# A change to a kernel

A Trainium2 kernel in Tile for eight cores. Each change is traced through the code before it is run; then its result is given, and at the end why.

## The inputs

From the reference program:

~~~python
kernel_name = 'mk_xattn_ffn_d1_seqx_r4_da4cec'
~~~

The reference program's inputs, by name, type and shape, before any split over the cores:

~~~text
x: bfloat16 [16, 100, 256]
ctx_1024: bfloat16 [16, 361, 256]
L0_xattn_Wq: bfloat16 [256, 256]
L0_xattn_bq: bfloat16 [256]
L0_xattn_Wk: bfloat16 [256, 256]
L0_xattn_bk: bfloat16 [256]
L0_xattn_Wv: bfloat16 [256, 256]
L0_xattn_bv: bfloat16 [256]
L0_xattn_Wo: bfloat16 [256, 256]
L0_xattn_bo: bfloat16 [256]
L0_ffn_gate_w: bfloat16 [32, 256]
L0_ffn_gate_bias: bfloat16 [32]
L0_ffn_w_gate: bfloat16 [32, 128, 256]
L0_ffn_w_up: bfloat16 [32, 128, 256]
L0_ffn_w_down: bfloat16 [32, 256, 128]
L0_ffn_sh_gate: bfloat16 [256, 256]
L0_ffn_sh_up: bfloat16 [256, 256]
L0_ffn_sh_down: bfloat16 [256, 256]
~~~

## The kernel

This version passes the check below.

~~~python
import concourse.bass as bass
import concourse.tile as tile
from concourse import mybir
from concourse.libnrt import get_dma_mask_from_physical, logical_to_physical_core_id
F32 = mybir.dt.float32
BF = mybir.dt.bfloat16
FH = mybir.dt.float16
ACT = mybir.ActivationFunctionType
ALU = mybir.AluOpType
AX = mybir.AxisListType
ALL = [list(range(8))]
ENG = mybir.EngineType
NEG = -1e30
T = 100
NE = 4
def input_shard_spec():
    eight = ("core_a", "core_b", "hbm")
    return {
        "x": (eight, None, None),
        "ctx_1024": (eight, None, None),
        "L0_ffn_w_gate": (eight, None, None),
        "L0_ffn_w_up": (eight, None, None),
        "L0_ffn_w_down": (eight, None, None),
    }
def kernel(tc, ins, outs):
    nc = tc.nc
    out = outs[0]
    V, S, G, PE, SP = nc.vector, nc.scalar, nc.gpsimd, nc.tensor, nc.sync
    with tc.tile_pool(name="cst", bufs=1) as cst, \
            tc.tile_pool(name="wk", bufs=2) as wk, \
            tc.tile_pool(name="ex", bufs=9) as exp_, \
            tc.tile_pool(name="psA", bufs=4, space=bass.MemoryType.PSUM) as psA, \
            tc.tile_pool(name="psB", bufs=2, space=bass.MemoryType.PSUM) as psB, \
            tc.tile_pool(name="psY", bufs=2, space=bass.MemoryType.PSUM) as psY, \
            tc.manual_schedule(engines={ENG.PE, ENG.DVE, ENG.Activation, ENG.Pool, ENG.SP}):
        def bank(pool, dt=F32):
            return pool.tile([128, 512 if dt == F32 else 1024], dt, name="bank")
        steps = []
        def at(t, fn, *args):
            steps.append((t, len(steps), fn, args))
        def load(eng, name, shape, src):
            t = cst.tile(shape, BF, name=name)
            eng.dma_start(out=t[:], in_=src)
            return t
        W = {n: ins["L0_" + n] for n in ("xattn_Wq", "xattn_Wk", "xattn_Wv", "xattn_Wo", "xattn_bq", "xattn_bk",
                                         "xattn_bv", "xattn_bo", "ffn_gate_w", "ffn_gate_bias", "ffn_w_gate",
                                         "ffn_w_up", "ffn_w_down", "ffn_sh_gate", "ffn_sh_up", "ffn_sh_down")}
        bqk = cst.tile([128, 2, 2], BF, name="bqk")
        xt = load(SP, "xt", [T, 2, 256], ins["x"][:, :, :].rearrange("b t d -> t b d"))
        cx = load(S, "cx", [T, 2, 256], ins["ctx_1024"][:, 0:T, :].rearrange("b t d -> t b d"))
        wkk = load(SP, "wkk", [128, 2, 256], W["xattn_Wk"][:, :].rearrange("(c p) n -> p c n", p=128))
        wng = load(S, "wng", [128, NE, 256], W["ffn_w_gate"][:, :, :].rearrange("e i h -> i e h"))
        G.dma_start(out=bqk[:, :, 0], in_=W["xattn_bq"][:].rearrange("(c p) -> p c", p=128))
        G.dma_start(out=bqk[:, :, 1], in_=W["xattn_bk"][:].rearrange("(c p) -> p c", p=128))
        wnu = load(SP, "wnu", [128, NE, 256], W["ffn_w_up"][:, :, :].rearrange("e i h -> i e h"))
        wnd = load(SP, "wnd", [128, NE, 2, 128], W["ffn_w_down"][:, :, :].rearrange("e (p c) i -> p e c i", c=2))
        wq = load(SP, "wq", [128, 2, 256], W["xattn_Wq"][:, :].rearrange("(c p) n -> p c n", p=128))
        wv = load(SP, "wv", [128, 2, 256], W["xattn_Wv"][:, :].rearrange("(c p) n -> p c n", p=128))
        bvb = load(SP, "bvb", [T, 256], W["xattn_bv"][:].unsqueeze(0).to_broadcast([T, 256]))
        wo = load(SP, "wo", [128, 2, 256], W["xattn_Wo"][:, :].rearrange("(c p) n -> p c n", p=128))
        bob = load(SP, "bob", [T, 256], W["xattn_bo"][:].unsqueeze(0).to_broadcast([T, 256]))
        gwn = load(SP, "gwn", [32, 256], W["ffn_gate_w"][:, :])
        gbb = load(SP, "gbb", [T, 32], W["ffn_gate_bias"][:].unsqueeze(0).to_broadcast([T, 32]))
        sng = load(SP, "sng", [128, 2, 256], W["ffn_sh_gate"][:, :].rearrange("(s i) h -> i s h", i=128))
        snu = load(SP, "snu", [128, 2, 256], W["ffn_sh_up"][:, :].rearrange("(s i) h -> i s h", i=128))
        snd = load(SP, "snd", [128, 2, 256], W["ffn_sh_down"][:, :].rearrange("(p c) i -> p c i", c=2))
        idf = cst.tile([128, 128], F32, name="idf")
        V.memset(idf[:], 0.0)
        mkq = cst.tile([T, T], BF, name="mkq")
        V.memset(mkq[:], 0.0)
        mkk = cst.tile([T, T], BF, name="mkk")
        V.memset(mkk[:], 0.0)
        half = cst.tile([T, 2], F32, name="half")
        V.memset(half[:], -0.5)
        warm = cst.tile([T, 2], F32, name="warm")
        S.activation(out=warm[:], in_=half[:], func=ACT.Exp)
        G.affine_select(out=idf[:], in_=idf[:], compare_op=ALU.not_equal, fill=1.0, base=0,
                        pattern=[[-1, 128]], channel_multiplier=1)
        G.affine_select(out=mkq[:], in_=mkq[:], compare_op=ALU.is_ge, fill=NEG, base=0,
                        pattern=[[-1, T]], channel_multiplier=1)
        G.affine_select(out=mkk[:], in_=mkk[:], compare_op=ALU.is_ge, fill=NEG, base=0,
                        pattern=[[1, T]], channel_multiplier=-1)
        one = cst.tile([128, 2], F32, name="one")
        V.memset(one[:, 0:1], 0.0)
        V.memset(one[:, 1:2], 1.0)
        for j in range(4):
            V.memset(one[32 * j:32 * j + 16, 0:1], 1.0)
            V.memset(one[32 * j:32 * j + 16, 1:2], 0.0)
        oneq = cst.tile([128, 2], F32, name="oneq")
        V.tensor_scalar(out=oneq[:], in0=one[:], scalar1=0.25, scalar2=None, op0=ALU.mult)
        mst = [cst.tile([T, 2, 272], FH, name=f"mst{b}") for b in range(2)]
        cmb = [cst.tile([T, 128], FH, name=f"cmb{b}") for b in range(2)]
        gsp = [cst.tile([T, 12], F32, name=f"gsp{b}") for b in range(2)]
        tog = [cst.tile([T, 8], F32, name=f"tog{b}") for b in range(2)]
        V.memset(mst[0][:], 0.0)
        idb = cst.tile([128, 128], BF, name="idb")
        V.tensor_copy(out=idb[:], in_=idf[:])
        idh = cst.tile([128, 128], FH, name="idh")
        V.tensor_copy(out=idh[:], in_=idf[:])
        va = cst.tile([T, 2, 16, 17], FH, name="va")
        bkf = cst.tile([128, 2, 2], F32, name="bkf")
        bqp = cst.tile([128, 2, 2], F32, name="bqp")
        def more_constants():
            G.memset(va[:, :, :, 16:17], 1.0)
            G.memset(mst[1][:], 0.0)
            for b in range(2):
                G.memset(cmb[b][:], 0.0)
                G.memset(gsp[b][:], -1e30)
        def biases():
            for p in range(2):
                G.tensor_scalar(out=bkf[:, :, p], in0=bqk[:, :, 1], scalar1=1.0, scalar2=one[:, p:p + 1],
                                op0=ALU.add, op1=ALU.mult)
            G.tensor_scalar(out=bkf[:], in0=bkf[:], scalar1=-1.0, scalar2=None, op0=ALU.add)
            for p in range(2):
                G.tensor_scalar(out=bqp[:, :, p], in0=bqk[:, :, 0], scalar1=oneq[:, p:p + 1], scalar2=None,
                                op0=ALU.mult)
        def normalise(t, dst, src):
            st = wk.tile([T, 6], F32, name="st")
            mv = wk.tile([T, 2], F32, name="mv")
            ve = wk.tile([T, 1], F32, name="ve")
            rs = wk.tile([T, 1], F32, name="rs")
            at(t, lambda: V.bn_stats(out=st[:], in_=src))
            at(t + .40, lambda: V.bn_aggr(out=mv[:], in_=st[:]))
            at(t + .54, lambda: V.tensor_scalar(out=ve[:], in0=mv[:, 1:2], scalar1=1e-5, scalar2=None, op0=ALU.add))
            at(t + .75, lambda: G.tensor_tensor(out=rs[:], in0=ve[:], in1=half[:, 0:1], op=ALU.pow))
            at(t + 1.40, lambda: V.tensor_scalar(out=dst, in0=src, scalar1=mv[:, 0:1], scalar2=rs[:],
                                                 op0=ALU.subtract, op1=ALU.mult))
        xn = cst.tile([T, 2, 256], FH, name="xn")
        xnT = [cst.tile([128, 2, T], FH, name=f"xnT{b}") for b in range(2)]
        qq = [cst.tile([128, 2, 2, T], FH, name=f"qq{b}") for b in range(2)]
        kk = [cst.tile([128, 2, 2, T], FH, name=f"kk{p}") for p in range(2)]
        ctT = cst.tile([128, 2, 200], BF, name="ctT")
        def ctx_transposed():
            ps = bank(psB, BF)
            for c in range(2):
                for b in range(2):
                    PE.transpose(out=ps[:, c * 200 + b * T:c * 200 + (b + 1) * T],
                                 in_=cx[:, b, 128 * c:128 * c + 128], identity=idb[0:T, 0:T])
            S.copy(out=ctT[:].rearrange("p c t -> p (c t)"), in_=ps[:, 0:400])
        def keys():
            ps = bank(psB)
            for m in range(2):
                for c in range(2):
                    PE.matmul(ps[:, 200 * m:200 * m + 200], wkk[:, c, 128 * m:128 * m + 128], ctT[:, c, :],
                              start=c == 0, stop=c == 1)
            for p in range(2):
                for m in range(2):
                    src = ps[:, 200 * m:200 * m + 200]
                    dst = kk[p][:, m].rearrange("p b k -> p (b k)")
                    if p == 0:
                        V.tensor_scalar(out=dst, in0=src, scalar1=one[:, p:p + 1], scalar2=bkf[:, m, p:p + 1],
                                        op0=ALU.mult, op1=ALU.add)
                    else:
                        S.activation(out=dst, in_=src, func=ACT.Identity, scale=one[:, p:p + 1],
                                     bias=bkf[:, m, p:p + 1])
        def x_transposed(b):
            ps = bank(psB, FH)
            for c in range(2):
                PE.transpose(out=ps[:, T * c:T * c + T], in_=xn[:, b, 128 * c:128 * c + 128],
                             identity=idh[0:T, 0:T])
            V.tensor_copy(out=xnT[b][:].rearrange("p c t -> p (c t)"), in_=ps[:, 0:200])
        def queries(b):
            ps = bank(psB)
            for m in range(2):
                for c in range(2):
                    PE.matmul(ps[:, T * m:T * m + T], wq[:, c, 128 * m:128 * m + 128], xnT[b][:, c, :],
                              start=c == 0, stop=c == 1)
            for p in range(2):
                for m in range(2):
                    src = ps[:, T * m:T * m + T]
                    dst = qq[b][:, p, m, :]
                    if p == 0:
                        V.tensor_scalar(out=dst, in0=src, scalar1=oneq[:, p:p + 1], scalar2=bqp[:, m, p:p + 1],
                                        op0=ALU.mult, op1=ALU.add)
                    else:
                        S.activation(out=dst, in_=src, func=ACT.Identity, scale=oneq[:, p:p + 1],
                                     bias=bqp[:, m, p:p + 1])
        mine = [cst.tile([128, 768], BF, name=f"mine{k}") for k in range(NE)]
        wall = [cst.tile([128, 8, 768], BF, name=f"wall{k}") for k in range(NE)]
        wsh = cst.tile([128, 2, 768], BF, name="wsh")
        every = [cst.tile([T, 7, 256], BF, name=f"every{b}") for b in range(2)]
        ob = [cst.tile([T, 256], BF, name=f"ob{b}") for b in range(2)]
        def transpose6(t, dst, g, u, d, eng, gap=(0, 0, 0)):
            box = []
            def pair(n, two):
                if not box:
                    box.append(bank(psY, BF))
                for i, src in enumerate(two):
                    PE.transpose(out=box[0][:, 256 * n + 128 * i:256 * n + 128 * i + 128], in_=src, identity=idb[:])
            def copy():
                if eng is S:
                    S.copy(out=dst, in_=box[0][:, 0:768])
                else:
                    V.tensor_copy(out=dst, in_=box[0][:, 0:768])
            at(t + gap[0], pair, 0, (g[:, 0:128], g[:, 128:256]))
            at(t + gap[1], pair, 1, (u[:, 0:128], u[:, 128:256]))
            at(t + gap[2], pair, 2, d)
            at(t + gap[2] + .45, copy)
        def send(k):
            cc.remote_dma_broadcast_einops(wall[k][:], mine[k][:], remote_sem=cc.sems[k], repeat="R p f -> S p R f")
        x1 = cst.tile([T, 2, 256], F32, name="x1")
        h32 = cst.tile([T, 2, 256], F32, name="h32")
        hT = cst.tile([128, 2, 2, T], FH, name="hT")
        hTf = cst.tile([128, 2, 2, T], F32, name="hTf")
        xb = cst.tile([T, 2, 256], F32, name="xb")
        gwT = cst.tile([128, 2, 32], F32, name="gwT")
        cT = [cst.tile([128, T], FH, name=f"cT{b}") for b in range(2)]
        mq4 = mkq[:].unsqueeze(1).to_broadcast([T, 4, T])
        mk4 = mkk[:].unsqueeze(1).to_broadcast([T, 4, T])
        def attend(b, t1, t2, t3):
            ps1 = [None] * 4
            ps2 = [None] * 4
            q2 = wk.tile([128, 2, 2, T], FH, name="q2")
            pt = wk.tile([T, 4, 400], FH, name="pt")
            def view(ps):
                return ps[0:T, 0:400].rearrange("q (p c k) -> q p c k", p=2, c=2)
            def masks(ps, j, m4):
                ps[j] = bank(psA)
                PE.matmul(ps[j][0:T, 0:400].rearrange("q (s k) -> q s k", s=4), idb[0:T, 0:T], m4,
                          start=True, stop=False)
            def scores1(p, c):
                for j in range(4):
                    r = slice(32 * j, 32 * j + 32)
                    PE.matmul(view(ps1[j])[:, p, c, :], qq[b][r, p, c, :], kk[p][r, c, b, :],
                              start=False, stop=p == 1 and c == 1)
            def rowmax(j):
                V.tensor_reduce(
                    out=mst[b][:, :, 0:256].rearrange("q p (c x) -> q p c x", c=2)[:, :, :, 32 * j + 16],
                    in_=view(ps1[j]), axis=AX.X, op=ALU.max)
            def maxT():
                pm = bank(psB)
                for p in range(2):
                    for c in range(2):
                        s = 2 * p + c
                        PE.matmul(pm[:, T * s:T * s + T],
                                  mst[b][:, p, 16 * p + 128 * c:16 * p + 128 * c + 128],
                                  idh[0:T, 0:T], start=True, stop=True)
                V.tensor_tensor(out=q2[:].rearrange("x p c q -> x (p c q)"),
                                in0=qq[b][:].rearrange("x p c q -> x (p c q)"), in1=pm[:, 0:400], op=ALU.add)
            def scores2(p, c):
                for j in range(4):
                    r = slice(32 * j, 32 * j + 32)
                    PE.matmul(view(ps2[j])[:, p, c, :], kk[p][r, c, b, :], q2[r, p, c, :],
                              start=False, stop=p == 1 and c == 1)
            def expo(j):
                S.activation(out=pt[:, j, :], in_=ps2[j][0:T, 0:400], func=ACT.Exp)
            for j in range(4):
                at(t1 + .2 * j, masks, ps1, j, mq4)
                at(t1 + 1.3 + .48 * j, rowmax, j)
                at(t2 - .9 + .3 * j, masks, ps2, j, mk4)
                at(t2 + 1.0 + .39 * j, expo, j)
            for p in range(2):
                for c in range(2):
                    at(t1 + .9 + .05 * (2 * p + c), scores1, p, c)
                    at(t2 + .75 + .05 * (2 * p + c), scores2, p, c)
            at(t2, maxT)
            box = {}
            rz = wk.tile([T, 16], F32, name="rz")
            on = wk.tile([T, 256], FH, name="on")
            oT = wk.tile([128, 2, T], FH, name="oT")
            def values(j):
                if j == 0:
                    box["po"] = bank(psB)
                for p in range(2):
                    for c in range(2):
                        s, h = 2 * p + c, 8 * c + 2 * j + p
                        PE.matmul(box["po"][0:T, 17 * h:17 * h + 17], pt[:, j, T * s:T * s + T], va[:, b, h, :],
                                  start=True, stop=True)
            def norm_o():
                pv = box["po"][0:T, 0:272].rearrange("q (h d) -> q h d", d=17)
                V.reciprocal(out=rz[:], in_=pv[:, :, 16])
                V.tensor_tensor(out=on[:].rearrange("q (h d) -> q h d", d=16), in0=pv[:, :, 0:16],
                                in1=rz[:].unsqueeze(2).to_broadcast([T, 16, 16]), op=ALU.mult)
            def oTs():
                ps = bank(psB, FH)
                for c in range(2):
                    PE.transpose(out=ps[:, T * c:T * c + T], in_=on[:, 128 * c:128 * c + 128],
                                 identity=idh[0:T, 0:T])
                V.tensor_copy(out=oT[:].rearrange("p c t -> p (c t)"), in_=ps[:, 0:200])
            def project_o():
                pw = bank(psB)
                for c in range(2):
                    PE.matmul(pw[0:T, 0:256], oT[:, c, :], wo[:, c, :], start=c == 0, stop=c == 1)
                V.tensor_tensor(out=x1[:, b, :], in0=pw[0:T, 0:256], in1=xb[:, b, :], op=ALU.add)
            def hTs():
                ps = bank(psB)
                for c in range(2):
                    PE.transpose(out=ps[:, T * c:T * c + T], in_=h32[:, b, 128 * c:128 * c + 128],
                                 identity=idf[0:T, 0:T])
                S.copy(out=hT[:, b].rearrange("x c t -> x (c t)"), in_=ps[:, 0:200])
                V.tensor_copy(out=hTf[:, b].rearrange("x c t -> x (c t)"), in_=ps[:, 0:200])
            for j in range(4):
                at(t2 + 1.5 + .39 * j, values, j)
            at(t3, norm_o)
            at(t3 + .75, oTs)
            at(t3 + 1.2, project_o)
            normalise(t3 + 1.9, h32[:, b, :], x1[:, b, :])
            at(t3 + 3.7, hTs)
            route(b, t3 + 4.4)
        def project_v(b):
            G.tensor_tensor(out=xb[:, b, :], in0=xt[:, b, :], in1=bob[:], op=ALU.add)
            ps = bank(psB)
            for c in range(2):
                PE.matmul(ps[0:T, 0:256], ctT[:, c, T * b:T * b + T], wv[:, c, :], start=c == 0, stop=c == 1)
            V.tensor_tensor(out=va[:, b, :, 0:16], in0=ps[0:T, 0:256].rearrange("k (h d) -> k h d", d=16),
                            in1=bvb[:].rearrange("k (h d) -> k h d", d=16), op=ALU.add)
        def gate_transposed():
            ps = bank(psB, BF)
            for c in range(2):
                PE.transpose(out=ps[:, 32 * c:32 * c + 32], in_=gwn[:, 128 * c:128 * c + 128],
                             identity=idb[0:32, 0:32])
            V.tensor_copy(out=gwT[:].rearrange("p c e -> p (c e)"), in_=ps[:, 0:64])
        def route(b, t):
            ex = wk.tile([T, 32], F32, name="ex")
            sc = wk.tile([T, 32], F32, name="sc")
            sb = wk.tile([T, 32], F32, name="sb")
            q4 = sb[:].rearrange("t (g m) -> t g m", m=4)
            hl = wk.tile([T, 2, 8, 2], F32, name="hl")
            m1 = wk.tile([T, 2, 8], F32, name="m1")
            m2 = wk.tile([T, 8], F32, name="m2")
            gm = wk.tile([T, 12], F32, name="gm")
            ma = wk.tile([T, 32], F32, name="ma")
            toe = wk.tile([T, 8], F32, name="toe")
            mr = wk.tile([T, 32], F32, name="mr")
            w = wk.tile([T, 32], F32, name="w")
            wsum = wk.tile([T, 1], F32, name="wsum")
            def logits():
                pl = bank(psB)
                for c in range(2):
                    PE.matmul(pl[0:T, 0:32], hTf[:, b, c, :], gwT[:, c, :], start=c == 0, stop=c == 1)
                S.activation(out=ex[:], in_=pl[0:T, 0:32], func=ACT.Exp, scale=-1.0)
            def transposed():
                ps = bank(psB, FH)
                PE.transpose(out=ps[:, 0:T], in_=cmb[b][:], identity=idh[0:T, 0:T])
                V.tensor_copy(out=cT[b][:], in_=ps[:, 0:T])
            at(t, logits)
            chain = (
                lambda: V.tensor_scalar(out=ex[:], in0=ex[:], scalar1=1.0, scalar2=None, op0=ALU.add),
                lambda: V.reciprocal(out=sc[:], in_=ex[:]),
                lambda: V.tensor_tensor(out=sb[:], in0=sc[:], in1=gbb[:], op=ALU.add),
                lambda: V.tensor_tensor(out=hl[:, 0], in0=q4[:, :, 0:2], in1=q4[:, :, 2:4], op=ALU.max),
                lambda: V.tensor_tensor(out=hl[:, 1], in0=q4[:, :, 0:2], in1=q4[:, :, 2:4], op=ALU.min),
                lambda: V.tensor_tensor(out=m1[:], in0=hl[:, :, :, 0], in1=hl[:, :, :, 1], op=ALU.max),
                lambda: V.tensor_tensor(out=m2[:], in0=hl[:, 0, :, 0], in1=hl[:, 0, :, 1], op=ALU.min),
                lambda: V.tensor_tensor(out=m2[:], in0=m2[:], in1=m1[:, 1], op=ALU.max),
                lambda: V.tensor_tensor(out=gsp[b][:, 0:8], in0=m1[:, 0], in1=m2[:], op=ALU.add),
                lambda: V.max(out=tog[b][:], in_=gsp[b][:, 0:8]),
                lambda: V.memset(tog[b][:, 4:8], -1e30),
                lambda: V.match_replace(out=gm[:], in_to_replace=tog[b][:], in_values=gsp[b][:], imm_value=-2e30),
                lambda: V.scalar_tensor_tensor(out=ma[:].rearrange("t (g m) -> t g m", m=4),
                                               in0=gm[:, 0:8].unsqueeze(2).to_broadcast([T, 8, 4]), scalar=-1e29,
                                               in1=q4, op0=ALU.is_le, op1=ALU.mult),
                lambda: V.max(out=toe[:], in_=ma[:]),
                lambda: V.match_replace(out=mr[:], in_to_replace=toe[:], in_values=ma[:], imm_value=-1e30),
                lambda: V.scalar_tensor_tensor(out=w[:], in0=mr[:], scalar=-1e29, in1=sc[:],
                                               op0=ALU.is_le, op1=ALU.mult, accum_out=wsum[:]),
                lambda: V.tensor_scalar(out=wsum[:], in0=wsum[:], scalar1=1e-20, scalar2=None, op0=ALU.add),
                lambda: V.reciprocal(out=wsum[:], in_=wsum[:]),
                lambda: V.tensor_scalar(out=cmb[b][:, 0:32], in0=w[:], scalar1=wsum[:], scalar2=1.25,
                                        op0=ALU.mult, op1=ALU.mult),
            )
            for i, fn in enumerate(chain):
                at(t + .75 + .22 * i, fn)
            at(t + .8 + .22 * len(chain), transposed)
        yy = [None, None]
        a1s = {}
        def weights(n):
            if n == 0:
                return None, [wsh[:, s, :] for s in range(2)]
            k, m = divmod(n - 1, 2)
            rs = range(4 * m, 4 * m + 4)
            return [4 * r + k for r in rs], [wall[k][:, r, :] for r in rs]
        def up(b, n):
            es, wts = weights(n)
            nt = len(wts) * T
            pg = bank(psA)
            pu = bank(psA)
            for o, ps in ((0, pg), (256, pu)):
                for i, w_ in enumerate(wts):
                    for c in range(2):
                        PE.matmul(ps[:, T * i:T * i + T], w_[:, o + 128 * c:o + 128 * c + 128], hT[:, b, c, :],
                                  start=c == 0, stop=c == 1)
            th = exp_.tile([128, 400], FH, name="th")
            S.activation(out=th[:, 0:nt], in_=pg[:, 0:nt], func=ACT.Tanh, scale=0.5)
            us = exp_.tile([128, 400], FH, name="us")
            S.mul(out=us[:, 0:nt], in_=pu[:, 0:nt], mul=0.5 if es is None else 1.0)
            gs = exp_.tile([128, 400], FH, name="gs")
            V.scalar_tensor_tensor(out=gs[:, 0:nt], in0=th[:, 0:nt], scalar=1.0, in1=pg[:, 0:nt],
                                   op0=ALU.add, op1=ALU.mult)
            a1 = exp_.tile([128, 400], FH, name="a1")
            V.tensor_tensor(out=a1[:, 0:nt], in0=gs[:, 0:nt], in1=us[:, 0:nt], op=ALU.mult)
            a1s[b, n] = a1
        def scale(b, n):
            es, wts = weights(n)
            if es is None:
                return
            pc = bank(psB)
            for i, e in enumerate(es):
                PE.matmul(pc[:, T * i:T * i + T], idh[:, e:e + 1].to_broadcast([128, 128]), cT[b][:],
                          start=True, stop=True)
            cs = exp_.tile([128, 400], FH, name="cs")
            S.copy(out=cs[:], in_=pc[:, 0:400])
            act = exp_.tile([128, 400], FH, name="act")
            V.tensor_tensor(out=act[:], in0=a1s[b, n][:], in1=cs[:], op=ALU.mult)
            a1s[b, n] = act
        def down(b, n):
            es, wts = weights(n)
            if n == 0:
                yy[b] = bank(psY)
            act = a1s[b, n]
            for i, w_ in enumerate(wts):
                for c in range(2):
                    PE.matmul(yy[b][:, T * c:T * c + T], w_[:, 512 + 128 * c:512 + 128 * c + 128],
                              act[:, T * i:T * i + T], start=n == 0 and i == 0 and c == 0,
                              stop=n == 8 and i == 3 and c == 1)
        def finish(b):
            yT = wk.tile([128, 2, T], FH, name="yT")
            V.tensor_copy(out=yT[:].rearrange("p c t -> p (c t)"), in_=yy[b][:, 0:200])
            ps = bank(psB, FH)
            for c in range(2):
                PE.transpose(out=ps[0:T, 128 * c:128 * c + 128], in_=yT[:, c, :], identity=idh[:])
            V.tensor_tensor(out=ob[b][:].rearrange("t (h c) -> t c h", c=2),
                            in0=ps[0:T, 0:256].rearrange("t (c h) -> t c h", c=2),
                            in1=x1[:, b, :].rearrange("t (h c) -> t c h", c=2), op=ALU.add)
        ov = out[:, :, :].rearrange("(r b) t h -> t r b h", r=8)
        def gather(b):
            for arm in tc.SwitchCoreId([mybir.EngineType.Pool, mybir.EngineType.SP], n=128):
                rank = arm.logical % 8
                phys = [logical_to_physical_core_id(arm.logical - rank + r) for r in range(8)]
                mask = [get_dma_mask_from_physical(phys[r], phys[0]) for r in range(8)]
                if rank:
                    cc.remote_dma(every[b][:, rank - 1, :], ob[b][:], remote_sem=cc.sems[NE + b],
                                  pid=phys[0] % 8, routing_id=arm.pa.rid, dma_engine_mask=mask[rank])
                else:
                    SP.dma_start(out=ov[:, 0, b, :], in_=ob[b][:])
                    cc.wait_inc(cc.sems[NE + b], sum(bin(m).count("1") for m in mask[1:]), acquire=[every[b][:]])
                    SP.dma_start(out=ov[:, 1:8, b, :], in_=every[b][:])
        normalise(10.9, xn[:, 0, :], xt[:, 0, :])
        normalise(11.25, xn[:, 1, :], xt[:, 1, :])
        at(11.5, ctx_transposed)
        at(11.0, biases)
        at(12.5, more_constants)
        at(12.7, x_transposed, 0)
        at(12.9, keys)
        for k in range(NE):
            transpose6(13.0, mine[k][:], wng[:, k, :], wnu[:, k, :], (wnd[:, k, 0, :], wnd[:, k, 1, :]),
                       S if k % 2 == 0 else V,
                       ((0, .95, 1.9), (.1, 1.0, 2.2), (2.6, 2.7, 2.8), (3.2, 3.3, 3.4))[k])
            at((15.4, 15.7, 16.3, 16.9)[k], send, k)
        at(13.8, queries, 0)
        at(13.9, x_transposed, 1)
        at(15.3, queries, 1)
        at(16.45, project_v, 0)
        at(20.9, project_v, 1)
        for s in range(2):
            transpose6(19.0 + .7 * s, wsh[:, s, :], sng[:, s, :], snu[:, s, :],
                       (snd[:, 0, 128 * s:128 * s + 128], snd[:, 1, 128 * s:128 * s + 128]), S if s == 0 else V)
        at(21.3, gate_transposed)
        attend(0, 14.3, 17.3, 20.2)
        attend(1, 18.5, 21.8, 24.7)
        seq = [(up, 0, 0), (up, 0, 1), (up, 0, 2), (up, 0, 3), (up, 0, 4), (down, 0, 0), (up, 1, 0), (down, 1, 0)]
        for n in range(1, 5):
            seq += [(scale, 0, n), (up, 1, n), (down, 0, n)]
        for n in range(1, 5):
            seq += [(scale, 1, n), (up, 0, n + 4), (down, 1, n)]
        for n in range(5, 9):
            seq += [(scale, 0, n), (up, 1, n), (down, 0, n)]
        seq += [(finish, 0), (gather, 0), (scale, 1, 5), (scale, 1, 6)]
        for n in range(5, 9):
            seq += [(down, 1, n)] + ([(scale, 1, n + 2)] if n < 7 else [])
        seq += [(finish, 1), (gather, 1)]
        cost = {up: .82, scale: .2, down: .41, finish: .2, gather: 0}
        t = 24.0
        for fn, *args in seq:
            at(t, fn, *args)
            t += cost[fn]
        with tc.collective(replica_groups=ALL, shared_outs=[w[:] for w in wall + every], sems=NE + 2) as cc:
            for k, (_, _, fn, args) in enumerate(sorted(steps, key=lambda s: s[:2])):
                fn(*args)
                if fn is send and args[0] == NE - 1:
                    for k in range(NE):
                        cc.wait_inc(cc.sems[k], 16, acquire=[wall[k][:]])
~~~

## The check

Each version is built for the chip and then run in the instruction-level simulator with its race detector on. The run must end, and the outputs must be finite and agree with the reference within bounds. A version can fail by a data race, a semaphore race, a deadlock, NaN or inf, wrong values, a read of memory that it has not written, or a refusal by the build. The simulator fills memory that was never written with NaN and refuses most reads of bytes that still belong to an earlier tile. Tile gives a tile its slot at its first write; tiles of one tag take their slots in the order in which the code first writes them, while other ready work may be reordered; a deadlock over slots is found when the kernel is built.

## Change 1, to the kernel above

~~~diff
--- before.py
+++ after.py
@@ -49,12 +49,12 @@
         xt = load(SP, "xt", [T, 2, 256], ins["x"][:, :, :].rearrange("b t d -> t b d"))
         cx = load(S, "cx", [T, 2, 256], ins["ctx_1024"][:, 0:T, :].rearrange("b t d -> t b d"))
         wkk = load(SP, "wkk", [128, 2, 256], W["xattn_Wk"][:, :].rearrange("(c p) n -> p c n", p=128))
-        wng = load(S, "wng", [128, NE, 256], W["ffn_w_gate"][:, :, :].rearrange("e i h -> i e h"))
-        G.dma_start(out=bqk[:, :, 0], in_=W["xattn_bq"][:].rearrange("(c p) -> p c", p=128))
-        G.dma_start(out=bqk[:, :, 1], in_=W["xattn_bk"][:].rearrange("(c p) -> p c", p=128))
+        S.dma_start(out=bqk[:, :, 1], in_=W["xattn_bk"][:].rearrange("(c p) -> p c", p=128))
+        wq = load(SP, "wq", [128, 2, 256], W["xattn_Wq"][:, :].rearrange("(c p) n -> p c n", p=128))
+        S.dma_start(out=bqk[:, :, 0], in_=W["xattn_bq"][:].rearrange("(c p) -> p c", p=128))
+        wng = load(SP, "wng", [128, NE, 256], W["ffn_w_gate"][:, :, :].rearrange("e i h -> i e h"))
         wnu = load(SP, "wnu", [128, NE, 256], W["ffn_w_up"][:, :, :].rearrange("e i h -> i e h"))
         wnd = load(SP, "wnd", [128, NE, 2, 128], W["ffn_w_down"][:, :, :].rearrange("e (p c) i -> p e c i", c=2))
-        wq = load(SP, "wq", [128, 2, 256], W["xattn_Wq"][:, :].rearrange("(c p) n -> p c n", p=128))
         wv = load(SP, "wv", [128, 2, 256], W["xattn_Wv"][:, :].rearrange("(c p) n -> p c n", p=128))
         bvb = load(SP, "bvb", [T, 256], W["xattn_bv"][:].unsqueeze(0).to_broadcast([T, 256]))
         wo = load(SP, "wo", [128, 2, 256], W["xattn_Wo"][:, :].rearrange("(c p) n -> p c n", p=128))
@@ -108,11 +108,11 @@
                 G.memset(gsp[b][:], -1e30)
         def biases():
             for p in range(2):
-                G.tensor_scalar(out=bkf[:, :, p], in0=bqk[:, :, 1], scalar1=1.0, scalar2=one[:, p:p + 1],
+                V.tensor_scalar(out=bkf[:, :, p], in0=bqk[:, :, 1], scalar1=1.0, scalar2=one[:, p:p + 1],
                                 op0=ALU.add, op1=ALU.mult)
-            G.tensor_scalar(out=bkf[:], in0=bkf[:], scalar1=-1.0, scalar2=None, op0=ALU.add)
+            V.tensor_scalar(out=bkf[:], in0=bkf[:], scalar1=-1.0, scalar2=None, op0=ALU.add)
             for p in range(2):
-                G.tensor_scalar(out=bqp[:, :, p], in0=bqk[:, :, 0], scalar1=oneq[:, p:p + 1], scalar2=None,
+                V.tensor_scalar(out=bqp[:, :, p], in0=bqk[:, :, 0], scalar1=oneq[:, p:p + 1], scalar2=None,
                                 op0=ALU.mult)
         def normalise(t, dst, src):
             st = wk.tile([T, 6], F32, name="st")
@@ -131,50 +131,48 @@
         kk = [cst.tile([128, 2, 2, T], FH, name=f"kk{p}") for p in range(2)]
         ctT = cst.tile([128, 2, 200], BF, name="ctT")
         def ctx_transposed():
-            ps = bank(psB, BF)
+            ps = bank(psY, BF)
             for c in range(2):
                 for b in range(2):
                     PE.transpose(out=ps[:, c * 200 + b * T:c * 200 + (b + 1) * T],
                                  in_=cx[:, b, 128 * c:128 * c + 128], identity=idb[0:T, 0:T])
             S.copy(out=ctT[:].rearrange("p c t -> p (c t)"), in_=ps[:, 0:400])
-        def keys():
-            ps = bank(psB)
-            for m in range(2):
-                for c in range(2):
-                    PE.matmul(ps[:, 200 * m:200 * m + 200], wkk[:, c, 128 * m:128 * m + 128], ctT[:, c, :],
+        def masked(m, dst, src, mul, add):
+            if m == 0:
+                V.tensor_scalar(out=dst, in0=src, scalar1=mul, scalar2=add, op0=ALU.mult, op1=ALU.add)
+            else:
+                S.activation(out=dst, in_=src, func=ACT.Identity, scale=mul, bias=add)
+        def keys(t, m):
+            box = []
+            def mm():
+                box.append(bank(psY))
+                for c in range(2):
+                    PE.matmul(box[0][:, 0:200], wkk[:, c, 128 * m:128 * m + 128], ctT[:, c, :],
                               start=c == 0, stop=c == 1)
+            def evac(p):
+                masked(m, kk[p][:, m].rearrange("p b k -> p (b k)"), box[0][:, 0:200],
+                       one[:, p:p + 1], bkf[:, m, p:p + 1])
+            at(t, mm)
             for p in range(2):
-                for m in range(2):
-                    src = ps[:, 200 * m:200 * m + 200]
-                    dst = kk[p][:, m].rearrange("p b k -> p (b k)")
-                    if p == 0:
-                        V.tensor_scalar(out=dst, in0=src, scalar1=one[:, p:p + 1], scalar2=bkf[:, m, p:p + 1],
-                                        op0=ALU.mult, op1=ALU.add)
-                    else:
-                        S.activation(out=dst, in_=src, func=ACT.Identity, scale=one[:, p:p + 1],
-                                     bias=bkf[:, m, p:p + 1])
+                at(t + .7 + .4 * p, evac, p)
         def x_transposed(b):
             ps = bank(psB, FH)
             for c in range(2):
                 PE.transpose(out=ps[:, T * c:T * c + T], in_=xn[:, b, 128 * c:128 * c + 128],
                              identity=idh[0:T, 0:T])
             V.tensor_copy(out=xnT[b][:].rearrange("p c t -> p (c t)"), in_=ps[:, 0:200])
-        def queries(b):
-            ps = bank(psB)
-            for m in range(2):
-                for c in range(2):
-                    PE.matmul(ps[:, T * m:T * m + T], wq[:, c, 128 * m:128 * m + 128], xnT[b][:, c, :],
+        def queries(t, b, m, dt=.6):
+            box = []
+            def mm():
+                box.append(bank(psB))
+                for c in range(2):
+                    PE.matmul(box[0][:, 0:T], wq[:, c, 128 * m:128 * m + 128], xnT[b][:, c, :],
                               start=c == 0, stop=c == 1)
+            def evac(p):
+                masked(m, qq[b][:, p, m, :], box[0][:, 0:T], oneq[:, p:p + 1], bqp[:, m, p:p + 1])
+            at(t, mm)
             for p in range(2):
-                for m in range(2):
-                    src = ps[:, T * m:T * m + T]
-                    dst = qq[b][:, p, m, :]
-                    if p == 0:
-                        V.tensor_scalar(out=dst, in0=src, scalar1=oneq[:, p:p + 1], scalar2=bqp[:, m, p:p + 1],
-                                        op0=ALU.mult, op1=ALU.add)
-                    else:
-                        S.activation(out=dst, in_=src, func=ACT.Identity, scale=oneq[:, p:p + 1],
-                                     bias=bqp[:, m, p:p + 1])
+                at(t + dt + .3 * p, evac, p)
         mine = [cst.tile([128, 768], BF, name=f"mine{k}") for k in range(NE)]
         wall = [cst.tile([128, 8, 768], BF, name=f"wall{k}") for k in range(NE)]
         wsh = cst.tile([128, 2, 768], BF, name="wsh")
@@ -207,7 +205,7 @@
         cT = [cst.tile([128, T], FH, name=f"cT{b}") for b in range(2)]
         mq4 = mkq[:].unsqueeze(1).to_broadcast([T, 4, T])
         mk4 = mkk[:].unsqueeze(1).to_broadcast([T, 4, T])
-        def attend(b, t1, t2, t3):
+        def attend(b, t1, tm1, tmax, t2, tm2, t3):
             ps1 = [None] * 4
             ps2 = [None] * 4
             q2 = wk.tile([128, 2, 2, T], FH, name="q2")
@@ -228,13 +226,16 @@
                     out=mst[b][:, :, 0:256].rearrange("q p (c x) -> q p c x", c=2)[:, :, :, 32 * j + 16],
                     in_=view(ps1[j]), axis=AX.X, op=ALU.max)
             def maxT():
-                pm = bank(psB)
+                box["pm"] = bank(psB)
+                pm = box["pm"]
                 for p in range(2):
                     for c in range(2):
                         s = 2 * p + c
                         PE.matmul(pm[:, T * s:T * s + T],
                                   mst[b][:, p, 16 * p + 128 * c:16 * p + 128 * c + 128],
                                   idh[0:T, 0:T], start=True, stop=True)
+            def addmax():
+                pm = box["pm"]
                 V.tensor_tensor(out=q2[:].rearrange("x p c q -> x (p c q)"),
                                 in0=qq[b][:].rearrange("x p c q -> x (p c q)"), in1=pm[:, 0:400], op=ALU.add)
             def scores2(p, c):
@@ -244,17 +245,18 @@
                               start=False, stop=p == 1 and c == 1)
             def expo(j):
                 S.activation(out=pt[:, j, :], in_=ps2[j][0:T, 0:400], func=ACT.Exp)
+            box = {}
             for j in range(4):
-                at(t1 + .2 * j, masks, ps1, j, mq4)
-                at(t1 + 1.3 + .48 * j, rowmax, j)
-                at(t2 - .9 + .3 * j, masks, ps2, j, mk4)
-                at(t2 + 1.0 + .39 * j, expo, j)
+                at(tm1[j], masks, ps1, j, mq4)
+                at(tmax[j], rowmax, j)
+                at(tm2[j], masks, ps2, j, mk4)
+                at(t2 + 1.3 + .39 * j, expo, j)
             for p in range(2):
                 for c in range(2):
-                    at(t1 + .9 + .05 * (2 * p + c), scores1, p, c)
-                    at(t2 + .75 + .05 * (2 * p + c), scores2, p, c)
+                    at(t1 + .05 * (2 * p + c), scores1, p, c)
+                    at(t2 + 1.05 + .05 * (2 * p + c), scores2, p, c)
             at(t2, maxT)
-            box = {}
+            at(t2 + .5, addmax)
             rz = wk.tile([T, 16], F32, name="rz")
             on = wk.tile([T, 256], FH, name="on")
             oT = wk.tile([128, 2, T], FH, name="oT")
@@ -290,7 +292,7 @@
                 S.copy(out=hT[:, b].rearrange("x c t -> x (c t)"), in_=ps[:, 0:200])
                 V.tensor_copy(out=hTf[:, b].rearrange("x c t -> x (c t)"), in_=ps[:, 0:200])
             for j in range(4):
-                at(t2 + 1.5 + .39 * j, values, j)
+                at(t2 + 1.8 + .39 * j, values, j)
             at(t3, norm_o)
             at(t3 + .75, oTs)
             at(t3 + 1.2, project_o)
@@ -375,21 +377,21 @@
             nt = len(wts) * T
             pg = bank(psA)
             pu = bank(psA)
+            th = exp_.tile([128, 400], FH, name="th")
+            us = exp_.tile([128, 400], FH, name="us")
+            gs = exp_.tile([128, 400], FH, name="gs")
+            a1 = exp_.tile([128, 400], FH, name="a1")
+            a1s[b, n] = a1
             for o, ps in ((0, pg), (256, pu)):
                 for i, w_ in enumerate(wts):
                     for c in range(2):
                         PE.matmul(ps[:, T * i:T * i + T], w_[:, o + 128 * c:o + 128 * c + 128], hT[:, b, c, :],
                                   start=c == 0, stop=c == 1)
-            th = exp_.tile([128, 400], FH, name="th")
             S.activation(out=th[:, 0:nt], in_=pg[:, 0:nt], func=ACT.Tanh, scale=0.5)
-            us = exp_.tile([128, 400], FH, name="us")
             S.mul(out=us[:, 0:nt], in_=pu[:, 0:nt], mul=0.5 if es is None else 1.0)
-            gs = exp_.tile([128, 400], FH, name="gs")
             V.scalar_tensor_tensor(out=gs[:, 0:nt], in0=th[:, 0:nt], scalar=1.0, in1=pg[:, 0:nt],
                                    op0=ALU.add, op1=ALU.mult)
-            a1 = exp_.tile([128, 400], FH, name="a1")
             V.tensor_tensor(out=a1[:, 0:nt], in0=gs[:, 0:nt], in1=us[:, 0:nt], op=ALU.mult)
-            a1s[b, n] = a1
         def scale(b, n):
             es, wts = weights(n)
             if es is None:
@@ -401,7 +403,7 @@
             cs = exp_.tile([128, 400], FH, name="cs")
             S.copy(out=cs[:], in_=pc[:, 0:400])
             act = exp_.tile([128, 400], FH, name="act")
-            V.tensor_tensor(out=act[:], in0=a1s[b, n][:], in1=cs[:], op=ALU.mult)
+            (V if b == 1 and n > 5 else G).tensor_tensor(out=act[:], in0=a1s[b, n][:], in1=cs[:], op=ALU.mult)
             a1s[b, n] = act
         def down(b, n):
             es, wts = weights(n)
@@ -438,39 +440,43 @@
         normalise(10.9, xn[:, 0, :], xt[:, 0, :])
         normalise(11.25, xn[:, 1, :], xt[:, 1, :])
         at(11.5, ctx_transposed)
-        at(11.0, biases)
-        at(12.5, more_constants)
+        at(12.1, biases)
+        at(12.6, more_constants)
+        keys(12.45, 0)
         at(12.7, x_transposed, 0)
-        at(12.9, keys)
+        keys(12.9, 1)
+        queries(13.4, 0, 0)
+        queries(13.5, 0, 1)
         for k in range(NE):
-            transpose6(13.0, mine[k][:], wng[:, k, :], wnu[:, k, :], (wnd[:, k, 0, :], wnd[:, k, 1, :]),
-                       S if k % 2 == 0 else V,
-                       ((0, .95, 1.9), (.1, 1.0, 2.2), (2.6, 2.7, 2.8), (3.2, 3.3, 3.4))[k])
-            at((15.4, 15.7, 16.3, 16.9)[k], send, k)
-        at(13.8, queries, 0)
-        at(13.9, x_transposed, 1)
-        at(15.3, queries, 1)
-        at(16.45, project_v, 0)
+            transpose6((14.05, 15.4, 16.4, 17.3)[k], mine[k][:], wng[:, k, :], wnu[:, k, :],
+                       (wnd[:, k, 0, :], wnd[:, k, 1, :]), S, ((0, .25, .8), (0, 0, 0), (0, 0, 0), (0, 0, 0))[k])
+            at((15.9, 16.9, 17.6, 18.3)[k], send, k)
+        at(17.0, x_transposed, 1)
+        queries(17.75, 1, 0, 1.0)
+        queries(17.8, 1, 1, .5)
+        at(19.0, project_v, 0)
         at(20.9, project_v, 1)
         for s in range(2):
-            transpose6(19.0 + .7 * s, wsh[:, s, :], sng[:, s, :], snu[:, s, :],
-                       (snd[:, 0, 128 * s:128 * s + 128], snd[:, 1, 128 * s:128 * s + 128]), S if s == 0 else V)
+            transpose6(21.4 + .7 * s, wsh[:, s, :], sng[:, s, :], snu[:, s, :],
+                       (snd[:, 0, 128 * s:128 * s + 128], snd[:, 1, 128 * s:128 * s + 128]), S)
         at(21.3, gate_transposed)
-        attend(0, 14.3, 17.3, 20.2)
-        attend(1, 18.5, 21.8, 24.7)
-        seq = [(up, 0, 0), (up, 0, 1), (up, 0, 2), (up, 0, 3), (up, 0, 4), (down, 0, 0), (up, 1, 0), (down, 1, 0)]
+        attend(0, 15.0, (10.8, 10.9, 11.9, 12.0), (15.3, 15.8, 16.3, 16.8), 17.4, (16.0, 16.5, 17.0, 17.3), 21.0)
+        attend(1, 21.0, (19.4, 19.8, 20.2, 20.6), (21.6, 22.1, 23.0, 24.3), 24.8, (22.2, 22.7, 23.6, 24.8), 28.3)
+        seq = [(up, 0, 0), (up, 0, 1), (up, 0, 2), (up, 0, 3), (up, 0, 4), (down, 0, 0)]
         for n in range(1, 5):
-            seq += [(scale, 0, n), (up, 1, n), (down, 0, n)]
+            seq += [(scale, 0, n), (up, 0, n + 4), (down, 0, n)]
+        seq += [(up, 1, 0), (down, 1, 0)]
+        for n in range(5, 9):
+            seq += [(scale, 0, n), (up, 1, n - 4), (down, 0, n)]
+        seq += [(finish, 0), (gather, 0)]
         for n in range(1, 5):
-            seq += [(scale, 1, n), (up, 0, n + 4), (down, 1, n)]
-        for n in range(5, 9):
-            seq += [(scale, 0, n), (up, 1, n), (down, 0, n)]
-        seq += [(finish, 0), (gather, 0), (scale, 1, 5), (scale, 1, 6)]
+            seq += [(scale, 1, n), (up, 1, n + 4), (down, 1, n)]
+        seq += [(scale, 1, 5), (scale, 1, 6)]
         for n in range(5, 9):
             seq += [(down, 1, n)] + ([(scale, 1, n + 2)] if n < 7 else [])
         seq += [(finish, 1), (gather, 1)]
         cost = {up: .82, scale: .2, down: .41, finish: .2, gather: 0}
-        t = 24.0
+        t = 26.4
         for fn, *args in seq:
             at(t, fn, *args)
             t += cost[fn]
~~~

### Trace

1. Hunks, in the diff's order.
- Loads: `bqk` halves move from the Pool queue to `S`; `wq` moves earlier on `SP`; `wng` moves to `SP`.
- `biases`: five `tensor_scalar` ops on `bkf` and `bqp` move from `G` to `V`.
- `ctx_transposed`: its bank moves from `psB` to `psY`.
- `keys` and `queries`: split per `m`, with one bank each (`psY`, `psB`); evacuations become separate timed steps through `masked`.
- `attend`: explicit times for `masks` and `rowmax`; `maxT` is split from `addmax`; `expo` and `values` shift.
- `up`: the four `exp_.tile` calls and `a1s[b, n] = a1` move up.
- `scale`: the product goes to `G` unless `b == 1 and n > 5`.
- Timetable: new times for most steps, a new `seq`, and a start of `t = 26.4`.

2. Loads and `biases`. Both `bqk` halves are written before the steps are replayed, and `biases` is at 12.1. `one` and `oneq` are written inline earlier. `keys` evacuations start at 13.15 and `queries` evacuations at 14.0, so `bkf` and `bqp` have writers first. All operands are SBUF with [128,1] scalars, legal for `V`.

3. `psY`, two slots. ctx at 11.5 is evacuated at once by `S.copy`. `keys` m=0 runs its matmul at 12.45 and is read at 13.15 and 13.55 by `V`; m=1 runs at 12.9 and is read at 13.6 and 14.0 by `S`. Then `mine[0]` takes pairs at 14.05, 14.3 and 14.85 with its copy at 15.3; the others are 15.4/15.85, 16.4/16.85 and 17.3/17.75. `wsh` is 21.4/21.85 and 22.1/22.55. No more than two are live, and each new first write comes after the needed reader. `yy[0]` comes at 30.5. This pool holds up.

4. Sends at 15.9, 16.9, 17.6 and 18.3 follow the copies at 15.3, 15.85, 16.85 and 17.75. The four `wait_inc` calls come after the last send. The first `wall` read is in `up(0, 1)` at 27.22. The semaphores are unchanged.

5. `psB`, two slots, around 17. `x_transposed(1)` is at 17.0 and read at once. `maxT(0)` is at 17.4 and read by `addmax` at 17.9. `queries(1,0)` is at 17.75, `queries(1,1)` at 17.8. Does the last one hang, since both slots are then held? It needs the `maxT` bank, freed by `addmax`, which is placed later. `addmax` needs only PE work from 17.4, and no `V` instruction ahead of it needs a PE instruction after 17.8. PE merely waits. At 19.0 `project_v(0)` needs a slot; the m=1 query bank was freed by `S` at 18.3 and 18.6, and slots come from a free pool. `po` at 19.2 follows the `V` read at 19.05. Closed.

6. Values order. `scores1` of b=0 is at 15.0 to 15.15, after `qq[0]` (14.4 last) and `kk` (14.0 last). `rowmax` at 15.3 to 16.8 precedes `maxT` at 17.4. `q2` at 17.9 precedes `scores2` at 18.45. `va[0]` at 19.0 precedes `values` at 19.2. For b=1, `qq[1]` ends at 19.05 and `scores1` starts at 21.0; `mst[1]` is zeroed at 12.6. `box = {}` is created before any step using it runs.

7. Is `cT` ready for `scale`? `route(0, 25.4)` has 19 chain entries, so `transposed` is at 25.4 + .8 + 4.18 = 30.38. `scale(0,1)` is at 26.4 + 4.1 + .41 = 30.91. For b=1, `route` is at 32.7 and `transposed` at 37.68; `scale(1,1)` is at about 43.78. `hT[1]` at 32.0 precedes `up(1,0)` at about 36.63. No early read.

8. `scale` on `G`: `a1s`, `cs` and `act` are all SBUF tiles, so the Trainium skill's rule that GpSimd cannot touch PSUM is respected. The moved `tile()` calls change nothing about slots, because a slot is given at the first write. Nine slots per tag exceed the few live `a1` and `act` tiles.

9. `psA`, four slots, b=0. `ps1` takes all four at 10.8 to 12.0; `rowmax` frees them at 15.3, 15.8, 16.3 and 16.8; `ps2` takes them at 16.0, 16.5, 17.0 and 17.3. `expo` frees them at 18.7, 19.09, 19.48 and 19.87; `ps1` of b=1 takes them at 19.4, 19.8, 20.2 and 20.6. `rowmax` frees them at 21.6, 22.1, 23.0 and 24.3; `ps2` takes them at 22.2, 22.7, 23.6 and 24.8. All ordered.

10. `psA` at the start of `seq`. With `t2 = 24.8`, `at(t2 + 1.3 + .39 * j, expo, j)` gives 26.10, 26.49, 26.88 and 27.27. `t = 26.4` puts `up(0, 0)` between `expo(0)` and `expo(1)`. Only `ps2[0]`'s bank is free by then, while `up` needs two: `pg = bank(psA)` and `pu = bank(psA)`. Can `pu` wait harmlessly, as in step 5?

11. Follow the ACT order under `tc.manual_schedule(engines={... ENG.Activation ...})`: `expo(0)`, then in `up(0,0)` the Tanh on `pg`, then `S.mul(out=us[:, 0:nt], in_=pu[:, 0:nt], ...)`, then `expo(1)`. The first `pu` matmul needs a bank. The candidates are `ps2[1..3]`, each released only by `expo(1..3)`, and `pg`, released by `V.scalar_tensor_tensor`.

12. Could `pg`'s bank serve `pu`? `pg` is last read by the `gs` op, which needs only `th` and `pg`. Its `V` predecessors at 26.4 are route(0) chain entries, at 26.15 and 26.37; they depend on `logits` at 25.4, so they are not blocked. If the release of `pg` could be handed to `pu`, the queue would move. Yet in the code's order `S.mul` on `pu` stands before `V.scalar_tensor_tensor` on `pg`. A builder placing instructions in that order meets `pu` with no released slot. An allocator that lets `V` run ahead would escape; the printed lines do not show which holds.

13. Old timetable for comparison: `expo` of b=1 ran at 22.8 to 23.97 and `up(0,0)` at 24.0, so all four banks had their release ahead of `up`. The same overlap now recurs at `up(0, 1)` at 27.22, before `expo(3)` at 27.27. There too an ACT read of a new bank stands ahead of an `expo` that frees one.

14. Weighing. Data order, semaphores and operands close. The fault in view is the slot ring in `psA`: PE's write of `pu` waits for `expo(1)`, which stands on ACT behind `S.mul`, which waits for `pu`. The only way out is early reuse of `pg`'s bank. The forecast is a deadlock over PSUM slots found at the build, with some room for that escape.

Verdict before the run: it deadlocks (chance of passing: 33 in 100).

### Result

The version passed the check.

## Why change 1 passed

A near version deadlocked:

~~~text
concourse.bass_interp.DeadlockException: Deadlock detected!
Tile bank_413 (needed by I-414, InstMatmult from kernel.py::169) is waiting for a slot of tag 'bank' (without tag= or offset=, a tile's tag is its name) of pool 'psB' (bufs=2); all of that tag's slots are held by bank_403, bank_410.
If the tiles on a line above must be live at the same time, raise bufs= for their tag or give some of them another tag.
Core 0, ins I-415, InstMatmult from kernel.py::169 deadlocked waiting for instruction I-414, InstMatmult from kernel.py::169 to start in instruction I-415
[cut]
~~~

From that version to this one:

~~~diff
--- before.py
+++ after.py
@@ -455,5 +455,5 @@
         queries(17.75, 1, 0, 1.0)
         queries(17.8, 1, 1, .5)
-        at(17.85, project_v, 0)
+        at(19.0, project_v, 0)
         at(20.9, project_v, 1)
         for s in range(2):
~~~

The two versions part in `psB`, with two slots. In replay order `maxT` (17.4) takes one and `queries(17.75, 1, 0, 1.0)` the other, so `queries(17.8, 1, 1, .5)` must wait on PE for one to be freed. The `maxT` bank is freed by `addmax` on `V` at 17.9. That op needs no PE work later than the 17.4 matmuls, and nothing ahead of it on `V` needs later PE work, so the wait ends.

The near version had `at(17.85, project_v, 0)`. That put the `V.tensor_tensor` into `va` ahead of `addmax`. It needs `project_v` matmuls, which stand on PE behind the blocked query matmul. The cycle is query matmul, `addmax`, `project_v` add, `project_v` matmul, query matmul. The message fits: counting the printed lines, its `kernel.py::169` is the `PE.matmul` in `queries`. Of the four `queries` calls only `queries(17.8, 1, 1, .5)` waits for a slot that is freed after 17.85, so bank_413 is its bank, and bank_403 and bank_410 are those of `maxT` and the m=0 queries.

`at(19.0, project_v, 0)` places that add after `addmax`; its slot comes from the m=1 queries, evacuated on `S` at 18.3 and 18.6.

The deciding rule, taken from the code and the message: a slot's freeing instruction must not stand, in its engine's order, behind work that needs the slot's waiter, unless another of that tag's slots is freed without that work.

On a chip. No chip run of this version is shown, and a pass in the simulator leaves that open.

The trace in hindsight. Step 5 closed the real risk correctly. The error is in steps 12 and 14, on `psA`. Step 11 is right and named the escape: `pg` is released by `V.scalar_tensor_tensor`. Step 12 then treated a builder that places the read of `pu` before that op as an obstacle, although it had noted that `gs` needs only `th` and `pg`.

The printed code answers it. PE writes all of `pg` before `pu`. ACT runs Tanh on `pg` before `S.mul` on `pu`. `V` runs `gs` without waiting for `us`. So `pg` is freed while `S.mul` waits, `pu` takes its bank, `S.mul` runs, and `expo(1)` follows. Code order binds each engine's own queue here, as the near version shows on `V`; it does not hold `V` behind an `S` instruction that it does not depend on. Step 14's claim that the write of `pu` waits for `expo(1)` is therefore false: it waits for the `gs` op.

The times in step 13 are right, but its repeat at 27.22 also closes: `expo(1)` and `expo(2)`, at 26.49 and 26.88, stand ahead of `up(0, 1)`. The suspected second fault is absent from the passing version.

To carry over. When step times in a hand-ordered schedule move, take each tile that waits for a slot, find the instruction that frees one, and look on that engine for earlier work that needs the waiter or PE work queued behind it. Follow every holder, including a tile of the same step whose last reader is on another engine, before calling a cycle.
